# A change to a kernel

A Trainium2 kernel in raw Bass. Each change is traced through the code before it is run; then its result is given, and at the end why.

## The inputs

From the reference program:

~~~python
kernel_name = 'mk_gnn_ffn_d1_gnn_r8_0d09bc'
_drawn_inputs = setup_inputs
def setup_inputs(seed: int=0):
    np.random.seed(seed)
    _w = jnp.asarray
    def _rec_inputs():
        import jax
        import jax.numpy as jnp
        _gk = jax.random.key(seed)
        x = -0.000125 + 0.9999 * jax.random.normal(jax.random.fold_in(_gk, 1), (8192, 512), jnp.float32)
        src = jax.random.randint(jax.random.fold_in(_gk, 2), (131072,), 0, 8192, jnp.int32)
        dst = jax.random.randint(jax.random.fold_in(_gk, 3), (131072,), 0, 8192, jnp.int32)
        _o = jnp.argsort(dst, stable=True)
        src = src[_o]
        dst = dst[_o]
        edge_weight = jax.random.uniform(jax.random.fold_in(_gk, 12), (131072,), jnp.float32, 0.0, 0.999998)
        return (x, src, dst, edge_weight)
    x, src, dst, edge_weight = _rec_inputs()
    def _L0_gnn_setup():
        import jax, jax.numpy as jnp
        import numpy as np
        N_NODES = 8192
        N_EDGES = 65536
        FEAT_DIM = 512
        EMBED_DIM = 512
        key = jax.random.key(seed)
        k1, k2, k3, k4, k5 = jax.random.split(key, 5)
        x = jax.random.normal(k1, (N_NODES, FEAT_DIM), dtype=jnp.float32)
        limit = float(np.sqrt(6.0 / (EMBED_DIM + FEAT_DIM)))
        weight = jax.random.uniform(k2, (EMBED_DIM, FEAT_DIM), dtype=jnp.float32, minval=-limit, maxval=limit)
        row = jax.random.randint(k3, (N_EDGES,), 0, N_NODES, dtype=jnp.int64)
        col = jax.random.randint(k4, (N_EDGES,), 0, N_NODES, dtype=jnp.int64)
        vals = jax.random.uniform(k5, (N_EDGES,), dtype=jnp.float32)
        return {'x': x, 'weight': weight, 'row': row, 'col': col, 'vals': vals}
    _L0_gnn_all = _L0_gnn_setup()
    _L0_gnn_in = {k: v for k, v in _L0_gnn_all.items() if k in ('weight',)}
    del _L0_gnn_all
    def _L0_ffn_setup():
        import jax, jax.numpy as jnp
        import numpy as np
        MARK_AX = 0
        OP_MUL = 1
        OPCODE_BASE = 2
        ALU_LO, ALU_HI = (64, 80)
        AX_CARRY_LO, AX_CARRY_HI = (96, 112)
        OUTPUT_LO, OUTPUT_HI = (128, 144)
        NIB_A, NIB_B, RESULT, OP_START = (0, 1, 2, 3)
        GE_DIM = 160
        N_POS = 8
        N_LAYERS = 7
        OPCODE = 27
        def _decode_nibble(x16):
            return jnp.argmax(x16 > 0.5, axis=-1).astype(x16.dtype)
        key = jax.random.key(seed)
        k1, k2, k3 = jax.random.split(key, 3)
        x_bd = jax.random.uniform(k1, (4, 1024, 512), dtype=jnp.float32)
        W = jax.random.normal(k2, (N_LAYERS, GE_DIM, GE_DIM), dtype=jnp.float32) * 0.05
        b = jax.random.normal(k3, (N_LAYERS, GE_DIM), dtype=jnp.float32) * 0.01
        return {'x_bd': x_bd, 'W': W, 'b': b}
    _L0_ffn_all = _L0_ffn_setup()
    _L0_ffn_in = {k: v for k, v in _L0_ffn_all.items() if k in ('W', 'b')}
    del _L0_ffn_all
    return {'x': x, 'src': src, 'dst': dst, 'edge_weight': edge_weight, 'L0_gnn_weight': _L0_gnn_in['weight'], 'L0_ffn_W': _L0_ffn_in['W'], 'L0_ffn_b': _L0_ffn_in['b']}
def setup_inputs(seed=0):
    import zlib
    import numpy as np
    out = dict(_drawn_inputs(seed))
    spreads = {}
    factors = {}
    for name, (base, spread) in spreads.items():
        noise = np.random.default_rng([zlib.crc32(name.encode()), seed]).standard_normal(out[name].shape)
        drawn = base * np.exp(spread * noise) if base else spread * noise
        out[name] = jnp.asarray(drawn.astype(out[name].dtype))
    for name, factor in factors.items():
        out[name] = (out[name] * factor).astype(out[name].dtype)
    return out
~~~

## The kernel

This version passes the check below. Parts that the changes do not touch are left out, as marked.

~~~python
from contextlib import ExitStack
from itertools import chain, islice
import concourse.bass as bass
from concourse import mybir
F32 = mybir.dt.float32
I32 = mybir.dt.int32
I16 = mybir.dt.int16
BF16 = mybir.dt.bfloat16
ALU = mybir.AluOpType
ACT = mybir.ActivationFunctionType
AX_X = mybir.AxisListType.X
def gnn_ffn(nc, x, src, dst, edge_weight, gnn_w, ffn_w, ffn_b, x_blocks, out):
    P = 128
    N, D = x.shape
    E = src.shape[0]
    T = N // P
    KD = D // P
    PARTS = 4
    NC = E // (P * PARTS)
    NS = NC + T - 1
    NSP = NC + T
    AHEAD = 8
    MORE = 2 * AHEAD
    CH = PARTS * NC
    KEY = 13
    QB = (NC * P).bit_length() - 1
    RING = 10
    KEPT = 32
    STAGED_PARTS = 2
    WIDE = T - KEPT + RING
    SEEDS, OUTS = 3, 3
    XS = 8
    FILLED = 44
    SR = 8
    AGG = 4
    TURN_SLOTS = 6
    FFN_AT = STAGED_PARTS * NC + 64
    LOADS = 16
    FIRST_LOADS = 4
    LT = T // LOADS
    LAST_STEPS = 40
    L, G = ffn_w.shape[0], ffn_w.shape[1]
    GH = G // 2
    GP = 96
    LH = L - 2
    QUARTERS = 4
    QT = T // QUARTERS
    GS = 216
    PASSES = -(-QT * P // GS)
    HOT_TILES = [(h * QT, QT) for h in range(QUARTERS - 1)] + [(T - QT, QT // 2), (T - QT // 2, QT // 2)]
    PIECES = 7
    RANK_BEHIND = (1, 1)
    FAR_BEHIND = 2
    SPREAD_BEHIND = 1
    PACK_BEHIND = 3
    MARK_AX, OP_MUL, OPVAL = 0, 1, 2 + 27
    IN_A, IN_B, IN_OP, RESULT = 0, 1, 3 + 27, 2
    NIB0, OUT0 = 64, 128
    EPS = 1e-5
    MAGIC = float(3 << 22)
    assert N == 1 << KEY and 1 << QB == NC * P and NC + T < D and T == 64 and 32 * PARTS <= P
    def sort_slots():
        yield "pack", 0, 0
        for k in range(1, QB + 1):
            if k > 7:
                yield "turn", k, 0
                for _ in range(TURN_SLOTS):
                    yield "rest", k, 0
                yield "turned", k, 0
            yield "flip", k, 0
            for j in reversed(range(min(k, 7) if k <= 7 else 7, k) if k > 7 else range(k)):
                yield "keys", k, j
                yield "weights", k, j
            if 7 < k < QB:
                yield "turn", k, 1
                for _ in range(TURN_SLOTS):
                    yield "rest", k, 1
                yield "turned", k, 1
                for j in reversed(range(7)):
                    yield "keys", k, j
                    yield "weights", k, j
        yield "index", 0, 0
        yield "source", 0, 0
        for what in ("maxima", "counts", "rows"):
            yield what + " summed", 0, 0
            for _ in range(TURN_SLOTS):
                yield "rest", 0, 0
            yield what, 0, 0
    TURNS = 2 * (QB - 7) - 1
    SORT_SLOTS = list(sort_slots())
    ON_TENSOR = ("turn", "maxima summed", "counts summed", "rows summed")
    assert sum(what == "turn" for what, _, _ in SORT_SLOTS) == TURNS
    assert sum(what == "weights" for what, _, _ in SORT_SLOTS) % 2 == 1
    def plan():
        vector_times = {"pack": 6.0, "flip": 0.3, "keys": 0.65, "weights": 0.65, "turned": 1.9, "maxima": 2.5,
                        "counts": 2.0, "rows": 2.0, "index": 0.4, "source": 0.8}
        turn, tile, start = 0.9, 3.43, 15.5
        vector, tensor, n, behind, inverts, b = 3.0, start, 0, [], [], 0
        end = start + T * tile + turn * (TURNS + 3)
        head, is_open = 0, False
        for g in range(2):
            for at, (what, _, _) in enumerate(SORT_SLOTS):
                if g and vector > end - 12.0 and not is_open:
                    head = at
                    break
                if what in ON_TENSOR:
                    while n < T - 1 and tensor + tile / 2 < vector:
                        tensor, n = tensor + tile, n + 1
                    behind.append((n, g, what))
                    vector = tensor = max(vector, tensor)
                    vector, tensor = vector + turn, tensor + turn
                    is_open = True
                elif what != "rest":
                    is_open = False
                vector += vector_times.get(what, 0.0)
                inverts.append(0)
                while b < LOADS and (vector > start + (b * LT + 1) * tile or what in ON_TENSOR and b <= n // LT):
                    inverts[-1], b = inverts[-1] + 1, b + 1
        inverts[-1] += LOADS - b
        return behind, inverts, head
    LAST = (PARTS - 1) * NS
    TURN_LAYER = [LAST + 20 + 20 * l for l in range(L - 2)]
    READ_LAYER = [at + 10 for at in TURN_LAYER]
    PREPARE = [LAST + NC + (h + 1) * QT for h in range(QUARTERS - 1)]
    RANK = [PREPARE[0] + 12, PREPARE[1] + 14]
    PLACE = [at + 14 for at in RANK]
    FIRST_HOTS = PLACE[0] + 1
    FIRST_PACK = PARTS * NS - 6
    assert READ_LAYER[-1] < PREPARE[0] and PLACE[0] < RANK[1] and PLACE[1] < PARTS * NS
    assert FIRST_HOTS + QT // 2 < FIRST_PACK
    BEHIND_TILE, INVERTS, HEAD = plan()
    HEAD_TURNS = sum(what == "turn" for what, _, _ in SORT_SLOTS[:HEAD])
    def slots_with_steps():
        left = [(g, slot) for g in range(1, PARTS) for slot in SORT_SLOTS[HEAD if g == 1 else 0:]]
        def share(what):
            return {"keys": 1.0, "weights": 0.9, "turned": 0.9, "flip": 0.4, "rest": 0.5}.get(what, 0.7)
        found = [0] * (PARTS * NS)
        for part in range(1, PARTS):
            shares = [share(what) for g, (what, _, _) in left if g == part]
            first, end = max(0, (part - 1) * NS - LAST_STEPS), part * NS - LAST_STEPS
            room, at = (end - first) / sum(shares), 0.0
            for of_one in shares:
                found[first + int(at * room)] += 1
                at += of_one
        return found
    ctx = ExitStack()
    with ctx:
        def sb(name, shape, dt=F32):
            return ctx.enter_context(nc.sbuf_tensor(name, shape, dt))
        def sem(name):
            return ctx.enter_context(nc.semaphore(name))
        h_dram = nc.dram_tensor("h_rows", [N, D], F32, kind="Internal").ap()
        EARLY = 2 * LH * 2 * GP + 4 * GP + 4 * 2 * GS
        AT_S = RING * D
        AT_EARLY = AT_S + SR * P
        AT_IOTA = AT_EARLY + EARLY
        AT_DATA = AT_IOTA + N // 2
        AT_SORT = AT_DATA + PARTS * 3 * NC
        AT_TAB = AT_SORT + 4 * NC
        REGION = AT_TAB + NSP + NC + T
        rows = sb("rows", [P, T * D + REGION])
        x1 = rows[:, 0:T * D].rearrange("p (t f) -> p t f", f=D)
        region = rows[:, T * D:T * D + REGION]
        summed_dram = nc.dram_tensor("summed_rows", [(T - KEPT) * P, D], F32, kind="Internal").ap()
        def carver(start, end):
            at = [start]
            def carve(n, dt=F32):
                at[0] += n
                assert at[0] <= end, (at[0], end)
                v = region[:, at[0] - n:at[0]]
                return v if dt == F32 else v.bitcast(dt)
            return carve
        carve = carver(0, AT_EARLY)
        wT = carve(KD * D).rearrange("p (k f) -> p k f", k=KD)
        all_xT = carve(XS * D)
        xT = all_xT.rearrange("p (s k n) -> p s k n", s=XS, k=KD)
        w_load = all_xT[:, (XS - KD) * D:XS * D].rearrange("p (k f) -> p k f", k=KD)
        carve = carver(AT_EARLY, AT_IOTA)
        h_out = carve(4 * D).rearrange("p (s f) -> p s f", s=4)
        junk = carve(D).bitcast(BF16).rearrange("p (s f) -> p s f", s=2)
        far_f = carve(NC)
        wide_ring = rows[:, KEPT * D:T * D + AT_S].rearrange("p (s f) -> p s f", s=WIDE)
        ring = region[:, 0:AT_S].rearrange("p (s f) -> p s f", s=RING)
        def ring_of(g):
            return (wide_ring, WIDE) if g < STAGED_PARTS else (ring, RING)
        spread = region[:, AT_S:AT_EARLY].rearrange("p (s n) -> p s n", s=SR)
        carve = carver(AT_EARLY, AT_IOTA)
        fwT_area = carve(2 * LH * 2 * GP)
        all_fwT = fwT_area[0:GP, :]
        seed_in = fwT_area[:, 0:SEEDS * D].rearrange("p (s f) -> p s f", s=SEEDS)
        fwT = all_fwT.rearrange("p (h l e) -> p h l e", h=2, l=LH)
        all_fw_in = carve(4 * GP)[0:GP, :]
        fw_in = all_fw_in.rearrange("p (s e) -> p s e", s=2)
        act_area = carve(4 * 2 * GS)
        summed_out = act_area[:, 0:OUTS * D].rearrange("p (s f) -> p s f", s=OUTS)
        act_f = act_area[0:GP, :].rearrange("p (b h n) -> p b h n", b=2, h=2)
        first_hot = act_area.bitcast(BF16).rearrange("p (t n) -> p t n", t=QT)
        fw_load = act_f.rearrange("p b h n -> p (b h n)")[0:GH, 0:2 * LH * G].rearrange("p (h l d) -> p h l d", h=2, l=LH)
        iota_n = region[:, AT_IOTA:AT_DATA].bitcast(I16)
        carve = carver(AT_DATA, AT_SORT)
        parts = [(carve(NC, I32), carve(NC), carve(NC)) for _ in range(PARTS)]
        dst_i, src_f, weight = ([part[i] for part in parts] for i in range(3))
        carve = carver(AT_SORT, AT_TAB)
        keys = [carve(NC), carve(NC)]
        rest = carve(2 * NC)
        swaps = [rest[:, i * NC // 2:(i + 1) * NC // 2].bitcast(I32) for i in range(2)]
        other_weights = rest[:, NC:2 * NC]
        below = other_weights[:, 0:NC // P * T]
        over = rest[0:T, 0:NSP]
        carve = carver(AT_TAB, REGION)
        tile_of = carve(NSP).bitcast(I32)
        chunk_end = carve(NC).bitcast(I32)
        tile_end = carve(T).bitcast(I32)
        carve = carver(0, AT_EARLY)
        two_hots = carve(QT * GS).bitcast(BF16).rearrange("p (s t n) -> p s t n", s=2, t=QT)
        hot = carve(QT * 2 * 16).rearrange("p (t s j) -> p t s j", t=QT, s=2)
        valid = carve(QT)
        f_both = carve(QT)
        f_both_i = carve(3 * QT, I32).rearrange("p (s t) -> p s t", s=3)
        f_pair = carve(2 * QT).rearrange("p (t s) -> p t s", t=QT)
        f_res = carve(4 * GS)[0:1, :].rearrange("p (s n) -> p s n", s=2)
        answer = carve(GS // 2)[0:1, :].bitcast(BF16)
        carve = carver(AT_SORT, AT_TAB)
        packed = carve(2 * GS)[0:PIECES, :].rearrange("p (s n) -> p s n", s=2)
        def slot_hot(h):
            return two_hots[:, h % 2] if h else first_hot
# ... lines 227 to 249 left out
        before = sb("before", [P, P])
# ... lines 251 to 275 left out
        psum = ctx.enter_context(nc.psum_tensor("psum", [P, 8 * D], F32))
        banks = psum[:, 0:AGG * D].rearrange("p (t f) -> p t f", t=AGG)
        def bank(i, n=1):
            return psum[:, i * D:(i + n) * D]
        FAR_BANK, LOW_BANK, KEY_BANK, WEIGHT_BANK = 4, 4, 6, 7
        def ranks(h):
            return bank((7, 7, 6, 4)[h])[:, 0:QT + 1]
        def pack_bank(h):
            return bank(5 + 2 * (h % 2))[0:PIECES, 0:GS]
        spread_bank, out_bank = bank(6)[:, 0:GS], bank(4)[0:1, 0:2 * GS]
        def turned_layer(l):
            return bank(5 + l % 2)[0:GH, 0:2 * G]
# ... lines 288 to 305 left out
        s_wtr, s_wev = sem("w_transposed"), sem("w_evacuated")
        s_mean = sem("x_means_known")
        s_sd, s_rstd = sem("x_deviations"), sem("x_deviations_inverted")
        s_xt = [sem(f"xT_loaded{j}") for j in range(XS // 2)]
        s_mm, s_hev = sem("multiplied"), sem("h_evacuated")
        s_far, s_far_turned, s_far_known = sem("far_column"), sem("far_turned"), sem("far_known")
        s_hst = [sem(f"h_stored{u}") for u in range(4)]
        s_gat = [sem(f"rows_gathered{k}") for k in range(RING)]
        s_landed = sem("chunks_landed")
        s_free = sem("slots_free")
        s_fill = sem("late_rows_filled")
        s_near = sem("needed_rows_stored")
        s_seed_in = [sem(f"seed_rows_loaded{k}") for k in range(SEEDS)]
        s_summed = [sem(f"summed_rows_stored{k}") for k in range(OUTS)]
        s_op = sem("spreads_ready")
        s_done = sem("steps_summed")
        s_seed = sem("banks_seeded")
        s_agg = sem("tiles_added")
        s_fw, s_win, s_fb = sem("ffn_w_loaded"), sem("ffn_in_loaded"), sem("ffn_b_loaded")
        s_fz = sem("ffn_in_cleared")
        s_fwt, s_fwe = sem("ffn_w_transposed"), sem("ffn_w_evacuated")
        s_ev = sem("tile_steps")
        s_norm = sem("normalise_steps")
        s_gain = sem("gain_and_shift_ready")
        s_alldev = sem("all_deviations")
        s_seq = sem("place_steps")
        s_y = sem("outputs_but_one_hots")
        s_ln = sem("answer_steps")
        s_mark = sem("marks_ready")
        s_rank2 = sem("quarter_ranked")
        s_place = sem("quarter_placed")
        s_hotf = sem("slot_hots_ready")
        s_pk = sem("features_packed_psum")
        s_pke = sem("features_packed")
        s_fs = [sem(f"layer_half{h}_summed") for h in range(2)]
        s_fa = [sem(f"layer_half{h}_ready") for h in range(2)]
        s_res = sem("results_summed")
        s_sp = sem("answers_spread")
        s_spe = sem("answers_picked")
        s_more = sem("further_passes_known")
        s_hot = sem("one_hots_added")
        s_out = sem("stored")
        r_hotf, r_pk, r_pke = sem("further_hots_ready"), sem("further_packed_psum"), sem("further_packed")
        r_fs = [sem(f"further_half{h}_summed") for h in range(2)]
        r_fa = [sem(f"further_half{h}_ready") for h in range(2)]
        r_res, r_ln, r_answer = sem("further_summed"), sem("further_steps"), sem("further_answers")
        r_sp, r_added, r_out = sem("further_spread"), sem("further_added"), sem("further_stored")
        block = ctx.enter_context(nc.Block())
        def counters(eng, *names):
            found = [ctx.enter_context(eng.register(name)) for name in names]
            for register in found:
                eng.reg_mov(register, 0)
            return found
        def ranges(g, i):
            first, last = max(0, i - NC + 1), min(T - 1, i)
            return ({"min_val": g * T + 1 + first, "max_val": g * T + 1 + last},
                    {"min_val": g * NC + 1 + i - last, "max_val": g * NC + 1 + i - first})
        def not_below_zero(eng, loaded, wanted):
            for of, to in zip(loaded, wanted):
                eng.reg_alu(to, of, 0, ALU.max)
        def row_of(g):
            return slice(32 * g, 32 * g + 1)
        SORT_STEPS = {"pack": 3, "flip": 1, "keys": 3, "weights": 2}
        BY_SCALAR = (TURNS, HEAD_TURNS) + (0,) * (PARTS - 2)
        def weights_of(g):
            return other_weights, weight[g]
        def progress(turn):
            steps = turns = buffer = 0
            for what, _, _ in SORT_SLOTS:
                if what == "turn":
                    if turns == turn:
                        break
                    turns += 1
                steps += SORT_STEPS.get(what, 0)
                buffer ^= what == "weights"
            return steps, buffer
        @block.sync
        def _(sp):
            def load_edges(g):
                for to, given, done_by in zip((src_f[g].bitcast(I32), dst_i[g], weight[g]), (src, dst, edge_weight), s_edge[g]):
                    sp.dma_start(to, given.rearrange("(g p t) -> g p t", g=PARTS, p=P)[g]).then_inc(done_by, 16)
            def load_x(i):
                n = T // LOADS
                sp.dma_start(x1[:, i * n:(i + 1) * n, :],
                             x[i * n * P:(i + 1) * n * P, :].rearrange("(t p) f -> p t f", p=P)).then_inc(s_x[i], 16)
            def load_pair(b):
                if b >= XS // 2:
                    sp.wait_ge(s_mm, 2 * b - XS + 2)
                elif 2 * b >= XS - KD:
                    sp.wait_ge(s_wtr, KD)
                j = b % (XS // 2)
                sp.dma_start(xT[:, 2 * j:2 * j + 2, :, :].rearrange("p s k n -> p s (k n)"),
                             x_blocks[2 * b:2 * b + 2, :, :].rearrange("t p f -> p t f")).then_inc(s_xt[j], 16)
            sp.dma_start(w_load, gnn_w.rearrange("(k p) f -> p k f", p=P)).then_inc(s_w, 16)
            load_edges(0)
            for i in range(FIRST_LOADS):
                if i < 2:
                    load_pair(i)
                load_x(i)
            for b in range(2, XS // 2):
                load_pair(b)
            to_fill = iter(range(FILLED, T, 2))
            more_x, more_edges = iter(range(FIRST_LOADS, LOADS)), iter(range(1, PARTS))
            for n in range(T):
                if n >= FILLED:
                    sp.wait_ge(s_fill, 16 * ((n - FILLED) // 2 + 1))
                sp.wait_ge(s_hev, n + 1)
                sp.dma_start(h_dram[n * P:(n + 1) * P, :], h_out[:, n % 4, :]).then_inc(s_hst[n % 4], 16)
                if n % 2:
                    if n // 2 + XS // 2 < T // 2:
                        load_pair(n // 2 + XS // 2)
                    late = next(to_fill, None) if n >= 2 * (LOADS - FIRST_LOADS) else None
                    if late is not None:
                        sp.dma_start(h_dram[late * P:(late + 2) * P, :], x[late * P:(late + 2) * P, :]).then_inc(s_fill, 16)
                    continue
                i = next(more_x, None)
                if i is not None:
                    load_x(i)
                    continue
                g = next(more_edges, None)
                if g is not None:
                    load_edges(g)
            def load_ffn():
                sp.wait_ge(s_fz, 3)
                for k in range(OUTS):
                    sp.wait_ge(s_summed[k], 16 * len(range(k, STAGED_PARTS * (T - KEPT), OUTS)))
                for h in range(2):
                    sp.dma_start(fw_load[:, h, :, :], ffn_w[1:L - 1, h * GH:(h + 1) * GH, :].rearrange("l e d -> e l d")
                                 ).then_inc(s_fw, 16)
                    yield
                with nc.allow_non_contiguous_dma(reason="columns of the first layer, and the biases: a few hundred words"):
                    for r, s, c in ((0, 0, IN_A), (2, 0, IN_B), (1, 1, IN_A), (3, 1, IN_B),
                                    *((r, s, IN_OP) for r in range(4, PIECES) for s in range(2))):
                        for h in range(2):
                            sp.dma_start(fw_in[r:r + 1, s, h * GP:h * GP + GH], ffn_w[0:1, h * GH:(h + 1) * GH, c]
                                         ).then_inc(s_win, 16)
                            yield
                    for h in range(2):
                        e = slice(h * GH, (h + 1) * GH)
                        sp.dma_start(bias[0:GH, h, :], ffn_b[0:L - 1, e].rearrange("l e -> e l")).then_inc(s_fb, 16)
                        yield
                        sp.dma_start(fw_out[0:GH, h:h + 1], ffn_w[L - 1, RESULT:RESULT + 1, e].rearrange("a e -> e a")
                                     ).then_inc(s_fb, 16)
                        yield
                    sp.dma_start(b_out[:, :], ffn_b[L - 1:L, RESULT:RESULT + 1]).then_inc(s_fb, 16)
            def landed(c):
                sp.wait_ge(s_gat[c % RING], 16 * (c // RING + 1))
                sp.sem_inc(s_landed, 1)
            ffn = load_ffn()
            for c in range(CH):
                landed(c)
                if c >= FFN_AT and c % 2 == 0:
                    next(ffn, None)
            out_v = out.rearrange("(t p) f -> p t f", p=P)
            late = OUT0 + 32
            def store_hots(h):
                for k, (first, n) in enumerate(HOT_TILES):
                    if first // QT == h:
                        sp.wait_ge(s_hot, k + 1)
                        sp.dma_start(out_v[:, first:first + n, OUT0:late], x1[:, first:first + n, OUT0:late]).then_inc(s_out, 16)
            for h in range(QUARTERS):
                t = slice(h * QT, (h + 1) * QT)
                sp.wait_ge(s_y, (h + 1) * QT)
                sp.dma_start(out_v[:, t, late:D], x1[:, t, late:D]).then_inc(s_out, 16)
                sp.dma_start(out_v[:, t, 0:OUT0], x1[:, t, 0:OUT0]).then_inc(s_out, 16)
                if h:
                    store_hots(h - 1)
            go, = counters(sp, "sp_more")
            sp.wait_ge(s_more, 1)
            sp.reg_load(go, more)
            store_hots(QUARTERS - 1)
            with sp.If_ne(go, 0):
                sp.wait_ge(r_added, 1)
                for h in range(QUARTERS):
                    t = slice(h * QT, (h + 1) * QT)
                    sp.dma_start(out_v[:, t, OUT0:late], x1[:, t, OUT0:late]).then_inc(r_out, 16)
                sp.wait_ge(r_out, 16 * QUARTERS)
            sp.wait_ge(s_out, 16 * (2 * QUARTERS + len(HOT_TILES)))
        @block.gpsimd
        def _(pool):
            pool.iota(iota_p[:, :], [[1, P]], base=0, channel_multiplier=0,
                      allow_small_or_imprecise_dtypes=True).then_inc(s_const, 1)
            pool.iota(part_i[:, :], [[0, 1]], base=0, channel_multiplier=1).then_inc(s_const, 1)
            pool.iota(iota_n, [[1, N]], base=0, channel_multiplier=0,
                      allow_small_or_imprecise_dtypes=True).then_inc(s_const, 1)
            pool.memset(ones[:, :], 1.0).then_inc(s_const, 1)
            pool.wait_ge(s_const, 4)
            pool.affine_select(out=ident[:, :], in_=ones[:, :], compare_op=ALU.is_equal, fill=0.0, base=0,
                               pattern=[[1, P]], channel_multiplier=-1).then_inc(s_const, 1)
            pool.affine_select(out=before[:, :], in_=ones[:, :], compare_op=ALU.is_gt, fill=0.0, base=0,
                               pattern=[[1, P]], channel_multiplier=-1).then_inc(s_const, 1)
            pool.iota(rev[:, :], [[0, 4], [-1, 16]], base=16, channel_multiplier=0,
                      allow_small_or_imprecise_dtypes=True).then_inc(s_const, 1)
            ends = counters(pool, *[f"chunk_end{k}" for k in range(MORE)])
            ended, far_read, far = counters(pool, "chunk_ended", "rows_read", "rows_wanted")
            held = [None]
            def slot_free(c):
                g, i = divmod(c, NC)
                if held[0] != c // MORE:
                    pool.wait_ge(s_tab, g + 1)
                    pool.reg_load(ends, chunk_end[row_of(g), i // MORE * MORE:(i // MORE + 1) * MORE])
                    held[0] = c // MORE
                not_below_zero(pool, ends[i % MORE:i % MORE + 1], [ended])
                pool.wait_ge(s_done, ended)
                pool.sem_inc(s_free, 1)
            def near_rows_stored():
                pool.wait_ge(s_far_known, 1)
                pool.reg_load(far_read, far_i[0:1, 1:2])
                pool.reg_alu(far, far_read, 0, ALU.max)
                for u in range(4):
                    pool.wait_ge(s_hst[u], far)
                    pool.sem_inc(s_near, 1)
            for c in range(CH):
                g, i = divmod(c, NC)
                into, n_slots = ring_of(g)
                if c >= n_slots:
                    slot_free(c - n_slots)
                if c >= RING:
                    pool.wait_ge(s_gat[c % RING], 16 * (c // RING))
                if i == 0:
                    pool.wait_ge(s_index, g + 1)
                if c == 0:
                    pool.wait_ge(s_sd, LOADS)
                    near_rows_stored()
                if c + 1 == T - KEPT:
                    pool.wait_ge(s_mm, T)
                if c == NC:
                    for u in range(4):
                        pool.wait_ge(s_hst[u], 16 * (T // 4))
                pool.indirect_dma_start(
                    into[:, (c + 1) % n_slots, :], None, h_dram,
                    bass.IndirectOffsetOnAxis(ap=dst_i[g][:, i:i + 1], axis=0),
                ).then_inc(s_gat[c % RING], 16)
            for h in range(QUARTERS):
                pool.wait_ge(s_mark, h + 1)
                for n in range(h * QT, (h + 1) * QT):
                    pool.tensor_scalar(x1[:, n, :], x1[:, n, :], gain[:, n:n + 1], shift[:, n:n + 1],
                                       ALU.mult, ALU.add).then_inc(s_y, 1)
        @block.scalar
        def _(act):
            act.preload_act_table(ACT.Sqrt)
            act.wait_ge(s_w, 16)
            sums = [0]
            def row_sum(a, func, bias, into):
                if sums[0] > 1:
                    act.wait_ge(s_sum, sums[0] - 1)
                act.activation(junk[:, sums[0] % 2, :], a, func, bias=bias, accum_out=into).then_inc(s_sum, 1)
                sums[0] += 1
            for k in range(KD):
                row_sum(w_load[:, k, :], ACT.Copy, 0.0, w_sum[:, k:k + 1])
            act.wait_ge(s_sum, sums[0])
            act.activation(w_sum[:, KD:2 * KD], w_sum[:, 0:KD], ACT.Copy, scale=-1.0 / D).then_inc(s_wmean, 1)
            act.wait_ge(s_wmean, 1)
            for k in range(KD // 2):
                act.activation(w_load[:, k, :], w_load[:, k, :], ACT.Identity, bias=w_sum[:, KD + k:KD + k + 1]
                               ).then_inc(s_wc, 1)
            def x_sums(n):
                act.wait_ge(s_x[n // LT], 16)
                row_sum(x1[:, n, :], ACT.Copy, 0.0, x_sum[:, n:n + 1])
            def x_means(b):
                act.wait_ge(s_sum, sums[0])
                act.activation(x_neg[:, b * LT:(b + 1) * LT], x_sum[:, b * LT:(b + 1) * LT], ACT.Copy, scale=-1.0 / D
                               ).then_inc(s_mean, 1)
                act.wait_ge(s_mean, b + 1)
            def x_squares(n):
                row_sum(x1[:, n, :], ACT.Square, x_neg[:, n:n + 1], x_sq[:, n:n + 1])
            def x_deviations(b):
                act.wait_ge(s_sum, sums[0])
                act.activation(x_sd[:, b * LT:(b + 1) * LT], x_sq[:, b * LT:(b + 1) * LT], ACT.Sqrt, bias=eps[:, 0:1],
                               scale=1.0 / D).then_inc(s_sd, 1)
            def w_out(k):
                act.wait_ge(s_wtr, k + 1)
                act.activation(wT[:, k, :], bank(k), ACT.Copy).then_inc(s_wev, 1)
            def h_rows_out(n):
                act.wait_ge(s_mm, n + 1)
                if n % LT == 0:
                    act.wait_ge(s_rstd, n // LT + 1)
                if n >= 4:
                    act.wait_ge(s_hst[n % 4], 16 * (n // 4))
                act.activation(h_out[:, n % 4, :], bank(n % 4), ACT.Copy, scale=x_rstd[:, n:n + 1]).then_inc(s_hev, 1)
            turned_out = [0, 0]
            def turn_out(g):
                turn = turned_out[g]
                turned_out[g] += 1
                buffer = progress(turn)[1]
                act.wait_ge(s_turn_k[g], turn + 1)
                act.activation(keys[buffer], turned_keys, ACT.Copy).then_inc(s_key_in[g], 1)
                act.wait_ge(s_turn_w[g], turn + 1)
                act.activation(weights_of(g)[buffer], turned_weights, ACT.Copy).then_inc(s_wgt_in[g], 1)
            def turns_out(n):
                for tile, g, what in BEHIND_TILE:
                    if tile == n and what == "turn":
                        turn_out(g)
            def statistics():
                for b in range(LOADS):
                    for n in range(b * LT, (b + 1) * LT):
                        x_sums(n)
                        yield
                    x_means(b)
                    yield
                    for n in range(b * LT, (b + 1) * LT):
                        x_squares(n)
                        yield
                    x_deviations(b)
                    yield
            known = statistics()
            def some_statistics(units):
                for _ in range(units):
                    next(known, None)
            act.wait_ge(s_v, 1)
            for k in range(KD):
                w_out(k)
            some_statistics(2 * LT + 2)
            for n in range(T):
                h_rows_out(n)
                turns_out(n)
                some_statistics(4)
            OUTSIDE = T - KEPT
            def outside(u):
                g, n = divmod(u, T)
                return g * OUTSIDE + n - KEPT if n >= KEPT else None
            def load_seed(k):
                g, n = divmod(k, OUTSIDE)
                if g > STAGED_PARTS:
                    return
                mine = slice(n * P, (n + 1) * P)
                if g:
                    stored = k - OUTSIDE
                    act.wait_ge(s_summed[stored % OUTS], 16 * (stored // OUTS + 1))
                act.dma_start(seed_in[:, k % SEEDS, :], summed_dram[mine, :] if g else x[KEPT * P:, :][mine, :]
                              ).then_inc(s_seed_in[k % SEEDS], 16)
            def seed(u):
                if u >= AGG:
                    act.wait_ge(s_agg, u - AGG + 1)
                k = outside(u)
                given = x1[:, u % T, :]
                if k is not None and u // T <= STAGED_PARTS:
                    act.wait_ge(s_seed_in[k % SEEDS], 16 * (k // SEEDS + 1))
                    given = seed_in[:, k % SEEDS, :]
                act.activation(bank((u + 1) % AGG), given, ACT.Copy).then_inc(s_seed, 1)
            def seed_read(u):
                k = outside(u)
                if k is not None and u // T <= STAGED_PARTS:
                    act.wait_ge(s_seed, u + 1)
                    load_seed(k + SEEDS)
            def add_up(u, n):
                act.wait_ge(s_done, ended[0])
                k = outside(u)
                if k is not None and u // T < STAGED_PARTS:
                    if k >= OUTS:
                        act.wait_ge(s_summed[k % OUTS], 16 * (k // OUTS))
                    act.activation(summed_out[:, k % OUTS, :], bank((u + 1) % AGG), ACT.Copy).then_inc(s_agg, 1)
                else:
                    act.activation(x1[:, n, :], bank((u + 1) % AGG), ACT.Copy).then_inc(s_agg, 1)
            def put_by(u):
                k = outside(u)
                if k is not None and u // T < STAGED_PARTS:
                    n = k % OUTSIDE
                    act.wait_ge(s_agg, u + 1)
                    act.dma_start(summed_dram[n * P:(n + 1) * P, :], summed_out[:, k % OUTS, :]
                                  ).then_inc(s_summed[k % OUTS], 16)
            def read_pack(h):
                act.wait_ge(s_pk, h + 1)
                act.activation(packed[:, h % 2, :], pack_bank(h), ACT.Copy).then_inc(s_pke, 1)
            ends = counters(act, *[f"tile_end{k}" for k in range(AHEAD)])
            ended = counters(act, "tile_ended")
            act.wait_ge(s_hev, T)
            for u in range(AGG):
                seed(u)
            for u in range(4):
                act.wait_ge(s_hst[u], 16 * (T // 4))
            for k in range(SEEDS):
                load_seed(k)
            for u in range(PARTS * T):
                g, n = divmod(u, T)
                if n == 0:
                    act.wait_ge(s_tab, g + 1)
                if n % AHEAD == 0:
                    act.reg_load(ends, tile_end[row_of(g), n:n + AHEAD])
                not_below_zero(act, ends[n % AHEAD:n % AHEAD + 1], ended)
                act.wait_ge(s_const, 7)
                if g < PARTS - 1:
                    add_up(u, n)
                else:
                    act.wait_ge(s_done, ended[0])
                    act.activation(x1[:, n, :], bank((u + 1) % AGG), ACT.Copy, accum_out=all_sum[:, n:n + 1]).then_inc(s_agg, 1)
                if u + AGG < PARTS * T:
                    seed(u + AGG)
                    seed_read(u + AGG - 1)
                    put_by(u)
                if g == PARTS - 1:
                    act.wait_ge(s_agg, u + 1)
                    if n:
                        act.wait_ge(s_ev, 2 * n)
                    act.activation(neg_mean[:, :], all_sum[:, n:n + 1], ACT.Copy, scale=-1.0 / D).then_inc(s_ev, 1)
                    act.wait_ge(s_ev, 2 * n + 1)
                    act.activation(bank(LOW_BANK), x1[:, n, :], ACT.Square, bias=neg_mean[:, 0:1],
                                   accum_out=all_sq[:, n:n + 1]).then_inc(s_ev, 1)
                    if n == T - 2:
                        read_pack(0)
                    if n % QT == QT - 1:
                        quarter = slice(n + 1 - QT, n + 1)
                        act.wait_ge(s_ev, 2 * n + 2)
                        act.activation(all_sd[:, quarter], all_sq[:, quarter], ACT.Sqrt, bias=eps[:, 0:1], scale=1.0 / D
                                       ).then_inc(s_alldev, 1)
            act.wait_ge(s_fb, 16 * 5)
            for h in range(QUARTERS):
                for l in range(L - 1):
                    for e in range(2):
                        act.wait_ge(s_fs[e], h * (L - 1) + l + 1)
                        act.activation(act_f[:, l % 2, e, :], bank(2 * (l % 2) + e)[0:GP, 0:2 * GS], ACT.Relu,
                                       bias=bias[:, e, l:l + 1]).then_inc(s_fa[e], 1)
# ... lines 718 to 737 left out
        def _(dve):
            steps = [0]
            def step(ins):
                steps[0] += 1
                ins.then_inc(s_v, 1)
                dve.wait_ge(s_v, steps[0])
# ... lines 744 to 753 left out
                def both(a, j):
                    return a.rearrange("p (b s d) -> p b s d", s=2, d=1 << (j if j < 7 else j - 7))
                def pairs(a, j):
                    return both(a, j)[:, :, 0, :], both(a, j)[:, :, 1, :]
                def single(a, j):
                    return a.rearrange("p (b d) -> p b d", d=1 << (j if j < 7 else j - 7))
# ... lines 760 to 880 left out
            def invert(b):
                dve.wait_ge(s_sd, b + 1)
                dve.reciprocal(x_rstd[:, b * LT:(b + 1) * LT], x_sd[:, b * LT:(b + 1) * LT]).then_inc(s_rstd, 1)
                inverted[0] += 1
# ... lines 885 to 911 left out
            def read_layer(l):
                dve.wait_ge(s_fz, 4)
                dve.wait_ge(s_fwt, l + 1)
                dve.tensor_copy(fwT[0:GH, :, l, :].rearrange("p h (s e) -> p h s e", s=2)[:, :, :, 0:GH],
                                turned_layer(l).rearrange("p (h s e) -> p h s e", h=2, s=2)).then_inc(s_fwe, 1)
            seq = [0]
            def done(ins):
                seq[0] += 1
                ins.then_inc(s_seq, 1)
                dve.wait_ge(s_seq, seq[0])
            def prepare(h):
                t = slice(h * QT, (h + 1) * QT)
                def wide(a, n):
                    return a[:, t].unsqueeze(2).to_broadcast([P, QT, n])
# ... lines 926 to 964 left out
            def place_quarter(h):
                t = slice(h * QT, (h + 1) * QT)
                dve.wait_ge(s_rank2, h + 1)
                dve.scalar_tensor_tensor(slot_of[:, t], ranks(h)[:, 0:QT], 1.0, marked[:, t], ALU.add, ALU.mult)
                done(dve.tensor_scalar(filled[:, h:h + 1], ranks(h)[0:1, QT:QT + 1], 1.0 / GS, None, ALU.mult))
                dve.tensor_scalar(active[:, h, :], iota_p[0:1, 0:PASSES], filled[:, h:h + 1], None, ALU.is_lt
                                  ).then_inc(s_place, 1)
                dve.wait_ge(s_place, h + 1)
            def hot_of_tile(h, i, hots):
                n = h * QT + i
                return dve.tensor_scalar(hots[:, i, :], iota_n[:, 1:GS + 1], slot_of[:, n:n + 1], None, ALU.is_equal)
            def slot_hots(h):
                for i in range(QT):
                    last = hot_of_tile(h, i, slot_hot(h))
                    if i == QT - 1:
                        last.then_inc(s_hotf, 1)
                    if i % 2:
                        yield
            prepared = [prepare(h) for h in range(QUARTERS)]
            first_hots = slot_hots(0)
            def beside_last_walk(at):
                for l in range(LH):
                    if at == READ_LAYER[l]:
                        read_layer(l)
                if at == PREPARE[0]:
                    dve.memset(zeros[:, :], 0.0)
                    dve.memset(ones_b[:, :], 1.0)
                    done(dve.memset(upto[:, :, :], 0.0))
                for h in range(len(PREPARE)):
                    if at >= PREPARE[h]:
                        next(prepared[h], None)
                for h in range(len(PLACE)):
                    if at == PLACE[h]:
                        place_quarter(h)
                if at >= FIRST_HOTS:
                    next(first_hots, None)
            dve.wait_ge(s_mm, T)
            following = chain(second, *[sort_edges(g) for g in range(2, PARTS)])
            for at, slots in enumerate(slots_with_steps()):
                build(*divmod(at, NS))
                for _ in range(slots):
                    next(following)
                if at >= LAST:
                    beside_last_walk(at)
                if at == SR:
                    dve.wait_ge(s_sd, LOADS)
                    for u in range(4):
                        dve.wait_ge(s_hst[u], 16 * (T // 4))
                    for cleared in (all_fw_in, bias.rearrange("p h l -> p (h l)"), fw_out[:, :]):
                        dve.memset(cleared, 0.0).then_inc(s_fz, 1)
                if at == LAST + SR + 1:
                    dve.wait_ge(s_seed, (STAGED_PARTS + 1) * T)
                    dve.memset(all_fwT, 0.0).then_inc(s_fz, 1)
            def answers(settle, wanted):
                settle(dve.tensor_scalar(f_res[:, 0, :], out_bank, b_out[:, 0:1], MAGIC, ALU.add, ALU.add))
                settle(dve.tensor_scalar(f_res[:, 1, :], f_res[:, 0, :], MAGIC, 0.0, ALU.subtract, ALU.max))
                settle(dve.tensor_scalar(f_res[:, 0, :], f_res[:, 1, :], 15.0, None, ALU.min))
                dve.scalar_tensor_tensor(answer, f_res[:, 0, GS:2 * GS], 16.0, f_res[:, 0, 0:GS], ALU.mult, ALU.add
                                         ).then_inc(wanted, 1)
            def known_slots(first, n):
                t = slice(first, first + n)
                dve.tensor_scalar(valid[:, 0:n], slot_of[:, t], GS + 0.5, None, ALU.is_lt)
            def pick(first, n, unread):
                for i in range(n):
                    last = dve.scalar_tensor_tensor(unread[:, i, :], iota_n[:, 1:GS + 1], slot_of[:, first + i:first + i + 1],
                                                    spread_bank, ALU.is_equal, ALU.mult, accum_out=f_both[:, i:i + 1])
                return last
            def nibble_hots(first, n, settle):
                t = slice(first, first + n)
                dve.scalar_tensor_tensor(valid[:, 0:n], slot_of[:, t], 0.5, valid[:, 0:n], ALU.is_gt, ALU.mult)
                settle(dve.tensor_copy(f_both_i[:, 0, 0:n], f_both[:, 0:n]))
                dve.tensor_scalar(f_both_i[:, 1, 0:n], f_both_i[:, 0, 0:n], 15, None, ALU.bitwise_and)
                settle(dve.tensor_scalar(f_both_i[:, 2, 0:n], f_both_i[:, 0, 0:n], 4, None, ALU.arith_shift_right))
                settle(dve.scalar_tensor_tensor(f_pair[:, 0:n, :].rearrange("p t s -> p s t"), f_both_i[:, 1:3, 0:n], 1.0,
                                                valid[:, 0:n].unsqueeze(1).to_broadcast([P, 2, n]), ALU.add, ALU.mult))
                settle(dve.tensor_tensor(hot[:, 0:n].rearrange("p t s j -> p (t s) j"),
                                         iota_p[:, 1:17].unsqueeze(1).to_broadcast([P, 2 * n, 16]),
                                         f_pair[:, 0:n, :].rearrange("p t s -> p (t s)").unsqueeze(2).to_broadcast([P, 2 * n, 16]),
                                         ALU.is_equal))
            def add_pairs(first, n):
                t = slice(first, first + n)
                return dve.scalar_tensor_tensor(x1[:, t, OUT0:OUT0 + 32], hot[:, 0:n].rearrange("p t s j -> p t (s j)"), 2.0,
                                                x1[:, t, OUT0:OUT0 + 32], ALU.mult, ALU.add)
# ... lines 1048 to 1079 left out
            def again(ins):
                ins.then_inc(r_ln, 1)
                dve.reg_add(settled, settled, 1)
                dve.wait_ge(r_ln, settled)
# ... lines 1084 to 1106 left out
        def _(pe):
            pe.wait_ge(s_const, 5)
            def turn_w():
                pe.wait_ge(s_wc, KD)
                for k in range(KD):
                    for j in range(KD):
                        last = pe.transpose(bank(k)[:, j * P:(j + 1) * P], w_load[:, j, k * P:(k + 1) * P], ident[:, :])
                    last.then_inc(s_wtr, 1)
            def multiply(n):
                pe.wait_ge(s_xt[n // 2 % (XS // 2)], 16 * (n // XS + 1))
                if n < 4:
                    pe.wait_ge(s_wev, KD)
                else:
                    pe.wait_ge(s_hev, n - 3)
                for k in range(KD):
                    last = pe.matmul(bank(n % 4), xT[:, n % XS, k, :], wT[:, k, :], start=(k == 0), stop=(k == KD - 1))
                last.then_inc(s_mm, 1)
# ... lines 1124 to 1138 left out
            def turn_maxima(g):
                steps, buffer = progress(TURNS)
                pe.wait_ge(s_sort[g], steps)
                for b in range(NC // P):
                    last = pe.transpose(bank(KEY_BANK)[:, b * P:(b + 1) * P], keys[buffer][:, b * P:(b + 1) * P], ident[:, :])
                last.then_inc(s_stair[g], 1)
            def sum_counts(g):
                pe.wait_ge(s_fin[g], 2)
                blocks = NC // P
                for b in range(blocks):
                    pe.matmul(counted[:, 0:T], ones[:, :], below[:, b * T:(b + 1) * T],
                              start=(b == 0), stop=(b == blocks - 1))
                for b in range(blocks):
                    last = pe.matmul(counted[0:T, T:T + 1], below[:, b * T:(b + 1) * T], ones[:, 0:1],
                                     start=(b == 0), stop=(b == blocks - 1))
                last.then_inc(s_stair[g], 1)
            def sum_rows(g):
                buffer = progress(TURNS)[1]
                pe.wait_ge(s_fin[g], 3)
                pe.matmul(turned_keys, ones[0:T, :], over[:, 0:NC], start=True, stop=True)
                pe.matmul(counted[:, 0:T], ones[0:T, :], over[:, NC:NSP], start=True, stop=True)
                pe.matmul(turned_weights, ones[0:T - 1, :], keys[1 - buffer][0:T - 1, :],
                          start=True, stop=True).then_inc(s_stair[g], 1)
# ... lines 1162 to 1181 left out
            def turn_layer(l):
                pe.wait_ge(s_fw, 32)
                if l >= 2:
                    pe.wait_ge(s_fwe, l - 1)
                for d in range(2):
                    for e in range(2):
                        o = d * G + e * GH
                        last = pe.transpose(turned_layer(l)[:, o:o + GH], fw_load[:, e, l, d * GH:(d + 1) * GH],
                                            ident[0:GH, 0:GH])
                last.then_inc(s_fwt, 1)
            def rank_quarter(h):
                t = slice(h * QT, (h + 1) * QT)
                pe.wait_ge(s_mark, h + 1)
                if h:
                    pe.wait_ge(s_place, h)
                if h == 3:
                    pe.wait_ge(s_ln, 1)
                pe.matmul(ranks(h), ones[:, :], upto[:, h, :], start=True, stop=False)
                pe.matmul(ranks(h)[:, 0:QT], before[:, :], marked[:, t], start=False, stop=True).then_inc(s_rank2, 1)
            def sum_pack(h, hots, into):
                for i in range(QT):
                    last = pe.matmul(into, f_in[:, h * QT + i, 0:PIECES], hots[:, i, :], start=(i == 0), stop=(i == QT - 1))
                return last
            def pack_quarter(h):
                pe.wait_ge(s_hotf, h + 1)
                if h == 0:
                    pe.wait_ge(s_fwe, LH)
                elif h == 1:
                    pe.wait_ge(s_place, 2)
                else:
                    pe.wait_ge(s_pke, h - 1)
                sum_pack(h, slot_hot(h), pack_bank(h)).then_inc(s_pk, 1)
# ... lines 1214 to 1216 left out
            def add_step(g, i):
# ... lines 1218 to 1229 left out
                pe.wait_ge(s_seed, tile_wanted)
                landed_in, n_slots = ring_of(g)
                pe.matmul(banks[:, bass.ds(pe.snap(tile_wanted) % AGG, 1), :].rearrange("p t f -> p (t f)"),
                          spread[:, slot % SR, :],
                          landed_in[:, bass.ds(pe.snap(chunk_wanted) % n_slots, 1), :].rearrange("p s f -> p (s f)"),
                          start=False, stop=True, skip_group_check=True).then_inc(s_done, 1)
            following = chain.from_iterable(((g, what) for what, _, _ in SORT_SLOTS[HEAD if g == 1 else 0:])
                                            for g in range(1, PARTS))
            for at, slots in enumerate(slots_with_steps()):
                add_step(*divmod(at, NS))
                for of_part, what in islice(following, slots):
                    of_sort(of_part, what)
                for l in range(LH):
                    if at == TURN_LAYER[l]:
                        turn_layer(l)
                for h in range(len(RANK)):
                    if at == RANK[h]:
                        rank_quarter(h)
                if at == FIRST_PACK:
                    pack_quarter(0)
            assert turned == [TURNS] * PARTS
            half_rows = [slice(e * GP, (e + 1) * GP) for e in range(2)]
            def halves(l):
                return [bank(2 * (l % 2) + e)[0:GP, 0:2 * GS] for e in range(2)]
            def first_layer(e, of_pass):
                for s in range(2):
                    last = pe.matmul(halves(0)[e][:, s * GS:(s + 1) * GS], fw_in[0:PIECES, s, half_rows[e]], packed[:, of_pass, :],
                                     start=True, stop=True)
                return last
            def layer(l, d, e):
                return pe.matmul(halves(l)[e], fwT[:, d, l - 1, half_rows[e]], act_f[:, (l - 1) % 2, d, :],
                                 start=(d == 0), stop=(d == 1))
            def last_layer():
                for d in range(2):
                    last = pe.matmul(out_bank, fw_out[:, d:d + 1], act_f[:, (L - 2) % 2, d, :],
                                     start=(d == 0), stop=(d == 1))
                return last
            def spread_answers():
                return pe.matmul(spread_bank, ones_b[:, :], answer, start=True, stop=True)
            def begin_pass(h):
                pe.wait_ge(s_pke, h + 1)
                for e in range(2):
                    first_layer(e, h % 2).then_inc(s_fs[e], 1)
            def spread_quarter(h):
                pe.wait_ge(s_ln, h + 1)
                if h:
                    pe.wait_ge(s_spe, h)
                else:
                    pe.wait_ge(s_place, 3)
                spread_answers().then_inc(s_sp, 1)
# ... lines 1280 to 1339 left out
_INS = ["x", "src", "dst", "edge_weight", "L0_gnn_weight", "L0_ffn_W", "L0_ffn_b"]
def kernel(**inputs):
# ... lines 1342 to 1347 left out
    for name in _INS:
        a = _np.ascontiguousarray(inputs[name])
        arrays[f"in_{name}"] = a
        args.append(nc.dram_tensor(f"in_{name}", a.shape, _mybir.dt.from_np(a.dtype), kind="ExternalInput").ap())
# ... lines 1352 to 1355 left out
    args.append(nc.dram_tensor("in_x_blocks", blocks.shape, _mybir.dt.from_np(blocks.dtype), kind="ExternalInput").ap())
    args.append(nc.dram_tensor("out_0", inputs["x"].shape, _mybir.dt.float32, kind="ExternalOutput").ap())
# ... lines 1358 to 1361 left out
~~~

## The check

Each version is built for the chip and then run in the instruction-level simulator with its race detector on. The run must end, and the outputs must be finite and agree with the reference within bounds. A version can fail by a data race, a semaphore race, a deadlock, NaN or inf, wrong values, a read of memory that it has not written, or a refusal by the build. The simulator fills memory that was never written with NaN and refuses most reads of bytes that still belong to an earlier tile. The race detector takes semaphore waits and drains, with what follows from them, as order. Queue order serves between TensorE's matmuls and transposes, except in the row-tile case below; on another engine it does not order a compute instruction's write after an earlier compute instruction's read, whatever the distance. It also counts as data races, when nothing orders them, two engines on one PSUM bank and 32-partition quadrant, reads included; two matmuls from different row tiles of one tiling mode into one bank and quadrant; and two Pool instructions in which different Q7 cores both read or both write the same 16 partitions, the cores being counted from each operand's start partition. A wait on an engine's compute instruction covers its earlier compute instructions. Most reads of SBUF or PSUM bytes last written under another tensor's name are refused, padding included.

## Change 1, to the kernel above

~~~diff
--- before.py
+++ after.py
@@ -26,7 +26,7 @@
     QB = (NC * P).bit_length() - 1
     RING = 10
     KEPT = 32
-    STAGED_PARTS = 2
+    STAGED_PARTS = 1
     WIDE = T - KEPT + RING
     SEEDS, OUTS = 3, 3
     XS = 8
@@ -498,7 +498,7 @@
                       allow_small_or_imprecise_dtypes=True).then_inc(s_const, 1)
             ends = counters(pool, *[f"chunk_end{k}" for k in range(MORE)])
             ended, far_read, far = counters(pool, "chunk_ended", "rows_read", "rows_wanted")
-            held = [None]
+            held, holds = [None], {}
             def slot_free(c):
                 g, i = divmod(c, NC)
                 if held[0] != c // MORE:
@@ -518,8 +518,10 @@
             for c in range(CH):
                 g, i = divmod(c, NC)
                 into, n_slots = ring_of(g)
-                if c >= n_slots:
-                    slot_free(c - n_slots)
+                at = WIDE - n_slots + (c + 1) % n_slots
+                if at in holds:
+                    slot_free(holds[at])
+                holds[at] = c
                 if c >= RING:
                     pool.wait_ge(s_gat[c % RING], 16 * (c // RING))
                 if i == 0:
~~~

### Trace

1. The hunks in order.
 - `STAGED_PARTS = 2` becomes 1. It touches `FFN_AT`, `ring_of`, the `s_summed` counts in `load_ffn`, `load_seed`, `seed`, `seed_read`, `add_up`, `put_by` and the DVE wait before `dve.memset(all_fwT, 0.0)`.
 - `held = [None]` gains a dictionary `holds` in the Pool program.
 - `slot_free(c - n_slots)` becomes a lookup of the last chunk in physical slot `at = WIDE - n_slots + (c + 1) % n_slots`.

2. Constants: T=64, NC=256, NS=319, CH=1024, WIDE=64-32+10=42, RING=10, OUTSIDE=32, LH=5, GS=216. Buffer sizes do not depend on `STAGED_PARTS`, so no space moves. `FFN_AT` goes from 576 to 320.

3. Does `at` name the same bytes in both views? `wide_ring` starts at `KEPT * D` and ends at `T * D + AT_S`, and `ring` is its last 10 slots. Ring slot s is therefore wide slot 32+s, and `WIDE - 10 + (c+1) % 10` gives that. For part 0, `at = (c+1) % 42`. The mapping is exact.

4. First trips: c=0 takes slot 1, c=40 takes slot 41, c=41 takes slot 0. None is in `holds`. c=42 takes slot 1 and frees chunk 0, as before. Calls in part 0: 214. From c=256 every ring slot is already held, adding 768, total 982. The old total was 470+512=982, so the `s_free` count is unchanged.

5. The switch, c=256: (257)%10=7, wide slot 39. Its last holder has c+1=39+210=249, so chunk 248. The old formula would have waited only for 246. The new one waits for 248, then 249 and 250 for c=257 and 258. c=259 takes slot 32, held by 241; c=260..265 take 242..247. c=266 takes slot 39 again, held by 256, and the distance stays 10 from there.

6. The sequence 248, 249, 250, 241..247 is not monotone. Can `ends` be stale? All lie in group 15 (240..255), so `held[0]` stays 15 and `ends[i % 16]` holds row 0's values. c=266 enters group 16, waits `s_tab` 2 and loads `row_of(1)`. A smaller `s_done` threshold after a larger one is simply already met.

7. PE reads `landed_in` at `chunk_wanted % n_slots`. The printed `ranges` starts chunks at `g * NC + 1`, matching `(c + 1) % n_slots` for g=1. Part of `add_step` is left out, its landed wait among the missing lines; the diff does not edit it.

8. x1 tiles 32..63 are the wide ring in part 0. Part 1 now writes them: u=96 gives k=32, and `u // T < 1` is false, so ACT writes `x1[:, 32, :]`. That follows `act.wait_ge(s_done, ended[0])` for a part 1 tile. TensorE matmuls complete in program order per the Trainium skill's TensorE page, so all part 0 reads are finished, and each consumed a landed gather. Part 1 gathers go only to `region`. No overlap remains.

9. Seeds: at u=96, `load_seed(32)` reads `summed_dram` tile 0 with stored=0, waiting `s_summed[0]` 16. It is issued from `seed_read(61)` in trip u=58, after `put_by(32)`. The last is k=63, stored=31, `s_summed[1]` at 16*11, which is the 11th store on that semaphore. k=64..66 return at `g > STAGED_PARTS`. For u=160, `u // T` is 2, so `given` is x1, written at u=96; `seed` waits `s_agg` 157. Correct.

10. Is `summed_out` free for `fw_load` at c=320? `load_ffn` waits for 11, 11 and 10 stores, which total 32, the part 0 number. The source bytes are done with. Could SP hang there? Tile 63 of part 0 needs chunks up to 255, all signalled before c=320; `seed(67)` needs `s_agg` 64, given by `add_up(63)`; `put_by(63)` then stores. `s_fz` 3 comes at step 8. No cycle appears.

11. The `fw_in`, `bias` and `fw_out` loads follow their memsets through `s_fz`. `fwT` overlaps `seed_in`; the memset at LAST+9 now waits `s_seed` 128. The last `seed_in` read is u=127, k=63, and it increments `s_seed` to 128 after its load landed. Closed.

12. With only 10 slots in part 1, can lookahead starve? Pool needs `s_tab` 2 at c=266 instead of 298. The sort of part 1 is scheduled within part 0's steps by `LAST_STEPS`, and those need only gathers up to 255. Sorting part 2 ends near step 598, needing part 1 chunks whose frees use `s_tab` 2 only. Bodies of `sort_edges`, `build` and `of_sort` are partly left out, and none is edited.

13. Weighing: the riskiest new access is the gather c=256 into wide slot 39 while chunk 248 may still be read. `slot_free(holds[at])` closes it. No count, seed or store disagrees with one staged part. The forecast is a pass, with residual doubt in the omitted lines.

Verdict before the run: it passes the check (chance of passing: 91 in 100).

### Result

The version passed the check. It also gave the right result on a Trainium2 chip.

## Why change 1 passed

A near version failed with a data race:

~~~text
RaceCondition: Single-core race (core 0)
WRITE(rows) without proper synchronization with prior op WRITE(rows) that updates rows_gathered8 to 400, but this WRITE only waited on rows_gathered8 >= 384. Both are SDMA packets (numbered per (queue, engine) ring, over the whole run, in the order their producers registered them): prior is packets on SWDGE queue 0 (qPoolDynamic) engines 0,1,2,3,4,5,6,7,8,9,10,11,12,13,14,15 (#248 on engine 0); current is packets on SWDGE queue 0 (qPoolDynamic) engines 0,1,2,3,4,5,6,7,8,9,10,11,12,13,14,15 (#256 on engine 0): same ring (engine 0), but no packet from #248 up to (not including) #256 carries DMB  [cut]
[cut]
~~~

From that version to this one:

~~~diff
--- before.py
+++ after.py
@@ -499,5 +499,5 @@
             ends = counters(pool, *[f"chunk_end{k}" for k in range(MORE)])
             ended, far_read, far = counters(pool, "chunk_ended", "rows_read", "rows_wanted")
-            held = [None]
+            held, holds = [None], {}
             def slot_free(c):
                 g, i = divmod(c, NC)
@@ -519,6 +519,8 @@
                 g, i = divmod(c, NC)
                 into, n_slots = ring_of(g)
-                if c >= n_slots:
-                    slot_free(c - n_slots)
+                at = WIDE - n_slots + (c + 1) % n_slots
+                if at in holds:
+                    slot_free(holds[at])
+                holds[at] = c
                 if c >= RING:
                     pool.wait_ge(s_gat[c % RING], 16 * (c // RING))
~~~

The easiest place to break is the first gather of part 1, where `ring_of` switches from `wide_ring` (42 slots) to `ring` (10 slots). The short ring is the last ten slots of the wide one. Chunk 256 goes to ring slot 257 % 10 = 7, which is wide slot 39. Its last holder was chunk 248, since 249 % 42 = 39.

The near version called `slot_free(c - n_slots)`, so it waited for the use of chunk 246, which says nothing about 248. Its message fits. `rows_gathered8` at 400 is the 25th gather on that semaphore, chunk 248. The wait it had seen, 384, is the 24th, chunk 238. The packet numbers #248 and #256 likely are the two chunks.

`at = WIDE - n_slots + (c + 1) % n_slots` with `slot_free(holds[at])` makes Pool wait on `s_done` for the real occupant. By then its matmul has consumed landed data. The link from landing to matmul runs through `s_landed` into `add_step`, whose wait is not printed.

The deciding rule comes from the message, and the Trainium skill's page on DMA bandwidth and descriptors agrees: two DMAs that write the same bytes are not ordered by being on the same engine or queue; a completion wait orders them. The other uses of `STAGED_PARTS` scale together: 32 stores, 64 staged seeds and the wait for `s_seed` 128.

The trace in hindsight. The forecast was right. Step 5 decided it: it found slot 39, occupant chunk 248 and the old formula's 246, exactly the pair behind the near version's message. Step 6 correctly closed the out-of-order releases 248, 249, 250, 241 to 247, all in group 15. Recounted and holding: 982 releases, `s_summed` counts 11, 11 and 10, `load_seed(32)` from trip 58, and `s_tab` 2 first needed at chunk 266.



Steps 7 and 12 rested partly on left-out bodies: the landed wait in `add_step`, and `build`, `sort_edges` and `of_sort`. The pass settles the doubt in step 12 about starvation with ten slots in the simulator, and the correct chip run showed no stall either.

To carry over. When a change moves the point at which a buffer ring switches to a shorter ring laid over the same bytes, compute the physical slot of each first write after the switch and check that the wait covers that slot's last occupant; a wait for the index minus the new ring length need not.
